# A change to a kernel

A Trainium2 kernel in raw Bass. Each change is traced through the code before it is run; then its result is given, and at the end why.

## The inputs

From the reference program:

~~~python
kernel_name = 'mk_decoder_preln_d2_seqx_r8_c7dfa6'
~~~

The reference program's inputs, by name, type and shape:

~~~text
x: float32 [32, 64, 128]
ctx_1024: float32 [32, 64, 128]
L0_attn_w_qkv: float32 [384, 128]
L0_attn_b_qkv: float32 [384]
L0_attn_ln_gamma: float32 [128]
L0_attn_ln_beta: float32 [128]
L0_xattn_w_q: float32 [128, 128]
L0_xattn_b_q: float32 [128]
L0_xattn_w_k: float32 [32, 128]
L0_xattn_b_k: float32 [32]
L0_xattn_w_v: float32 [32, 128]
L0_xattn_b_v: float32 [32]
L0_xattn_w_o: float32 [128, 128]
L0_xattn_b_o: float32 [128]
L0_ffn_gate_w: float32 [8, 128]
L0_ffn_lb_bias: float32 [8]
L0_ffn_expert_gate_w: float32 [8, 64, 128]
L0_ffn_expert_up_w: float32 [8, 64, 128]
L0_ffn_expert_down_w: float32 [8, 128, 64]
L0_ffn_shared_gate_w: float32 [128, 128]
L0_ffn_shared_up_w: float32 [128, 128]
L0_ffn_shared_down_w: float32 [128, 128]
L1_attn_Wkqv: float32 [16, 128, 264]
L1_attn_bkqv: float32 [16, 264]
L1_attn_Wp: float32 [128, 128]
L1_attn_bp: float32 [128]
L1_xattn_Wq: float32 [128, 128]
L1_xattn_bq: float32 [128]
L1_xattn_Wk: float32 [128, 128]
L1_xattn_bk: float32 [128]
L1_xattn_Wv: float32 [128, 128]
L1_xattn_bv: float32 [128]
L1_xattn_Wo: float32 [128, 128]
L1_xattn_bo: float32 [128]
L1_xattn_w1: float32 [64, 3]
L1_xattn_b1: float32 [64]
L1_xattn_w2: float32 [64, 64]
L1_xattn_b2: float32 [64]
L1_xattn_w3: float32 [1, 64]
L1_xattn_b3: float32 [1]
L1_ffn_w1: float32 [512, 128]
L1_ffn_conv_w: float32 [512, 1, 3]
L1_ffn_conv_b: float32 [512]
L1_ffn_w2: float32 [128, 512]
~~~

## The kernel

This version passes the check below. Parts that the changes do not touch are left out, as marked.

~~~python
from collections import namedtuple
from contextlib import ExitStack
import numpy as np
import concourse.bass as bass
from concourse import mybir
F32 = mybir.dt.float32
BF16 = mybir.dt.bfloat16
I32 = mybir.dt.int32
ALU = mybir.AluOpType
ACT = mybir.ActivationFunctionType
AX = mybir.AxisListType
B, S, D = 32, 64, 128
H, DH = 16, 8
P = 128
TILES = B * S // P
PAIRS = TILES // 2
TOK = 2 * P
PB = TOK // S
G = 4
HG = H // G
UNIT = 2 * HG * S
# ... lines 22 to 29 left out
PACKS = {
# ... lines 31 to 35 left out
    "D": [("D_wqT", H * D), ("D_wkT", H * D), ("D_wv", D), ("D_bq", H), ("D_bk", H), ("D_bv", D),
          ("D_wo", D), ("D_bo", D), ("D_causal", S)],
# ... lines 38 to 45 left out
    def __init__(self, sem, base=0):
        self.sem, self.base = sem, base
    def at(self, n):
        return self.base + (max(n, 0) if isinstance(n, int) else n)
def offsets():
    at, width = {}, {}
# ... lines 52 to 59 left out
def build(nc, x_in, ctx_in, packs_in, out):
    at, width = offsets()
    with ExitStack() as ctx:
        def sb(name, shape, dt=F32):
            return ctx.enter_context(nc.sbuf_tensor(name, shape, dt))
# ... lines 65 to 83 left out
        def w(name, rows=P):
            pack, o, n = at[name]
            return wt[pack][0:rows, o:o + n]
# ... lines 87 to 99 left out
        qT = sb("qT", [P, TOK])
# ... lines 101 to 120 left out
        big = sb("big", [P, TILES * H * S])
        kept = big[:].rearrange("p (t c) -> p t c", t=TILES)
        maps = big[:, FC * B * S:FC * B * S + H * D]
        hidden = big[:, 0:FC * B * S].rearrange("p (k n) -> p k n", k=FC)
        ksum = sb("ksum", [P, PB])
        bk64 = sb("bk64", [P, 1])
        ksb = sb("ksb", [P, PB, H])
        squares = sb("squares", [P, G, UNIT])
        esums = sb("esums", [P, 2, 2, H])
        feat = sb("feat", [P, 3, 2, H])
# ... lines 131 to 134 left out
        logt = sb("logt", [P, 2, H])
# ... lines 136 to 173 left out
        psT = [ctx.enter_context(nc.psum_tensor(f"psT{i}", [P, 512], F32)) for i in range(2)]
        psO = ctx.enter_context(nc.psum_tensor("psO", [P, 512], F32))
        psV = ctx.enter_context(nc.psum_tensor("psV", [P, 512], F32))
        tokensT = [xT, headsT]
        scorebank = [psS[0], psS[1], None]
        psK = ctx.enter_context(nc.psum_tensor("psK", [P, 512], F32))
        psQ = ctx.enter_context(nc.psum_tensor("psQ", [P, 512], F32))
        scorebank[2] = psQ
        hiddenbank = [psS[0], psS[1], psQ, psT[0], psT[1]]
        maskbank = [psS[0], psS[1], psT[0], psT[1]]
        downbank = [psV, psQ]
        psTb = [t[:, :].bitcast(BF16) for t in psT]
# ... lines 186 to 233 left out
        def pe_tokens_transposed(pe, a, j):
            n, s = a.n, a.s
            pe.wait_ge(n.normed.sem, n.normed.at(2 * j + 2))
            if a.wide:
                pe.wait_ge(s.q.sem, s.q.at(H * j))
            else:
                pe.wait_ge(s.k.sem, s.k.at(HG * j))
            if a is E1:
                pe.wait_ge(e.ksum.sem, e.ksum.at(j))
            for t in range(2):
                last = nc.tensor.transpose(psK[:, t * P:(t + 1) * P], xn[:, t, :], ident)
            last.then_inc(n.xT_ps.sem, 1)
        def pe_queries(pe, a, j):
            s = a.s
            pe.wait_ge(s.xT.sem, s.xT.at(j + 1))
            if a.wide:
                pe.wait_ge(s.pT.sem, s.pT.at(G * (j - 1)))
                pe.wait_ge(s.row.sem, s.row.at(j))
                for t in range(2):
                    o = psT[0][:, t * H:(t + 1) * H]
                    nc.tensor.matmul(o, xT[:, t * P:(t + 1) * P], rowq[:], start=True, stop=False)
                    last = nc.tensor.matmul(o, ones[:], biasprod[:], start=False, stop=True)
                last.then_inc(s.row_ps.sem, 1)
                return
            nc.tensor.matmul(psK[:, 0:TOK], w(a.w + "_wq"), xT[:], start=True, stop=True)
            if a.cross:
                pe.wait_ge(s.ctx.sem, s.ctx.at(16 * j + 16))
            nc.tensor.matmul(psK[:, TOK:2 * TOK], w(a.w + "_wk"), (cT if a.cross else xT)[:], start=True,
                             stop=True).then_inc(s.k_ps.sem, 1)
        def pe_front(pe, a, j):
            if a.queries:
                pe_tokens_transposed(pe, a, j)
                pe_queries(pe, a, j)
        def pe_value_projection(pe, a, j):
            s = a.s
            pe.wait_ge(s.v.sem, s.v.at(2 * j))
            if a.out_proj:
                pe.wait_ge(s.res.sem, s.res.at(j - 1))
            if a.cross:
                pe.wait_ge(s.vctx.sem, s.vctx.at(16 * j + 16))
            for b in range(PB):
                for e in range(2):
                    last = nc.tensor.matmul(psV[64 * e:64 * e + 64, b * 64:b * 64 + 64], (vT if a.cross else xT)[:, b * S:(b + 1) * S],
                                            w(a.w + "_wv")[:, 64 * e:64 * e + 64], start=True, stop=True)
            last.then_inc(s.v_ps.sem, 1)
        def act_tokens(act, a, j):
            n, s = a.n, a.s
            act.wait_ge(n.xT_ps.sem, n.xT_ps.at(j + 1))
            act.wait_ge(a.projected[0].sem, a.projected[0].at(a.projected[1] * j))
            if a.affine:
                nc.scalar.activation(xT[:], psK[:, 0:TOK], ACT.Identity, bias=w("beta"), scale=w("gamma")).then_inc(s.xT.sem, 1)
            else:
                nc.scalar.activation(xT[:], psK[:, 0:TOK], ACT.Copy).then_inc(s.xT.sem, 1)
        def act_queries(act, a, j, units=range(G)):
            s = a.s
            if isinstance(j, int) and j == 0:
                act.wait_ge(kb[a.st].sem, kb[a.st].at(2))
            act.wait_ge(s.k_ps.sem, s.k_ps.at(j + 1))
            for g in units:
# ... lines 293 to 301 stand in the diff
            act.wait_ge(s.scores.sem, s.scores.at(G * j))
            for h in range(HG):
                nc.scalar.activation(kx[:, h, :], psK[:, TOK:2 * TOK], ACT.Identity, bias=keybias[:, h:h + 1],
                                     scale=w("headmask")[:, h:h + 1]).then_inc(s.k.sem, 1)
        def dve_values(dve, a, j):
            s = a.s
            dve.wait_ge(s.v_ps.sem, s.v_ps.at(j + 1))
            dve.wait_ge(s.pv.sem, s.pv.at(G * j))
            v = psV[:, 0:PB * 64].rearrange("p (b q d) -> p b q d", b=PB, d=DH)
            bias = w(a.w + "_bv").rearrange("p (e q d) -> p e q d", e=2, d=DH)
            for e in range(2):
                r = slice(64 * e, 64 * e + 64)
                nc.vector.tensor_tensor(vbd[r, :, :, e, 0:DH], v[r, :, :, :], bc(bias[r, e, :, :], 1, PB),
                                        ALU.add).then_inc(s.v.sem, 1)
        def pe_scores(pe, a, j, units):
            s = a.s
            pe.wait_ge(s.q.sem, s.q.at(G * j + units[-1] + 1))
            pe.wait_ge(s.k.sem, s.k.at(HG * j + HG))
            pe.wait_ge(s.shift.sem, s.shift.at(G * j + max(units[-1] - 2, 0)))
            for g in units:
                for b in range(PB):
                    o = 64 * (b % 2)
                    last = nc.tensor.matmul(scorebank[g % 3][o:o + 64, (b // 2) * 256:(b // 2) * 256 + 256],
                                            qx[:, g, b * S:(b + 1) * S], kx[:, :, b * S:(b + 1) * S], start=True, stop=True)
                    if b == PB - 1:
                        last.then_inc(s.scores.sem, 1)
        def dve_rowmax(dve, a, j, g):
            s = a.s
            if a is E1 and g == 0:
                dve.wait_ge(e.kept.sem, e.kept.at(j))
            dve.wait_ge(s.scores.sem, s.scores.at(G * j + g + 1))
            nc.vector.tensor_reduce(rowmax[:, g, :, :].rearrange("p t h -> p (t h)"),
                                    scorebank[g % 3][:, :].rearrange("p (r m) -> p r m", m=S), AX.X, ALU.max).then_inc(s.rowmax.sem, 1)
        def dve_shift(dve, a, j, g):
            s = a.s
            dve.wait_ge(s.rowmax.sem, s.rowmax.at(G * j + g + 1))
            dve.wait_ge(s.exp.sem, s.exp.at(G * j + g - 3))
            if a is E1:
                dve.wait_ge(e_stored[g].sem, e_stored[g].at(16 * j))
            nc.vector.tensor_tensor(shifted[:, g, :].rearrange("p (r m) -> p r m", m=S),
                                    scorebank[g % 3][:, :].rearrange("p (r m) -> p r m", m=S),
                                    bc(rowmax[:, g, :, :].rearrange("p t h -> p (t h)"), 2, S), ALU.subtract).then_inc(s.shift.sem, 1)
        def act_exp(act, a, j, g):
            s = a.s
            act.wait_ge(s.shift.sem, s.shift.at(G * j + g + 1))
            if a is E2:
                nc.scalar.activation(tempered[:, g, :], tempered[:, g, :], ACT.Exp, scale=a.scale).then_inc(s.exp.sem, 1)
                return
            if a is E1:
                act.wait_ge(e.z.sem, e.z.at(G * j + g - 3))
                act.wait_ge(e.sq.sem, e.sq.at(G * j + g - 3))
            else:
                act.wait_ge(s.tr.sem, s.tr.at(G * j + g - 3))
            nc.scalar.activation(probs[:, g, :], shifted[:, g, :], ACT.Exp, scale=a.scale).then_inc(s.exp.sem, 1)
        def pe_transpose(pe, a, j, g):
            s = a.s
            pe.wait_ge(s.exp.sem, s.exp.at(G * j + g + 1))
            for k in range(4):
                last = nc.tensor.transpose(psT[a.tbank(g)][:, k * P:(k + 1) * P], a.p[:, g, k * P:(k + 1) * P], ident)
            last.then_inc(s.tr.sem, 1)
        def act_probsT(act, a, j, g):
            s = a.s
            act.wait_ge(s.tr.sem, s.tr.at(G * j + g + 1))
            nc.scalar.activation(probsT[:, g % 2, :, :].rearrange("p k n -> p (k n)"), psT[a.tbank(g)][:, :],
                                 ACT.Copy).then_inc(s.pT.sem, 1)
        def pe_values(pe, a, j, g):
            s = a.s
            if g == 0:
                pe.wait_ge(s.v.sem, s.v.at(2 * j + 2))
                pe.wait_ge(s.heads.sem, s.heads.at(j))
            pe.wait_ge(s.pT.sem, s.pT.at(G * j + g + 1))
            for t in range(2):
                for q in range(2):
                    hp = 2 * g + q
                    for b in range(2):
                        last = nc.tensor.matmul(O[64 * b:64 * b + 64, t, 2 * hp:2 * hp + 2, :],
                                                probsT[:, g % 2, 2 * t + q, 64 * b:64 * b + 64],
                                                vbd[:, 2 * t + b, hp, :, :], start=True, stop=True)
            last.then_inc(s.pv.sem, 1)
# ... lines 381 to 401 left out
        def pe_headsT(pe, a, j, more=True):
# ... lines 403 to 405 left out
            for t in range(2):
                last = nc.tensor.transpose(psV[:, TOK + t * P:TOK + (t + 1) * P], heads[:, t, :], ident)
            last.then_inc(s.headsT_ps.sem, 1)
        def pe_out(pe, a, j):
            s = a.s
            pe.wait_ge(s.headsT.sem, s.headsT.at(j + 1))
            for t in range(2):
                o = psV[:, TOK + t * D:TOK + (t + 1) * D]
                nc.tensor.matmul(o, headsT[:, t * P:(t + 1) * P], w(a.w + "_wo"), start=True, stop=False)
                last = nc.tensor.matmul(o, ones[0:1, 0:P], w(a.w + "_bo")[0:1, :], start=False, stop=True)
            last.then_inc(s.out_ps.sem, 1)
        def act_headsT(act, a, j):
# ... lines 418 to 420 left out
            nc.scalar.activation(headsT[:], psV[:, TOK:2 * TOK], ACT.Copy).then_inc(s.headsT.sem, 1)
        def dve_residual(dve, a, j):
            s = a.s
            if a.out_proj:
                dve.wait_ge(s.out_ps.sem, s.out_ps.at(j + 1))
                add = psV[:, TOK:2 * TOK].rearrange("p (t d) -> p t d", t=2)
# ... lines 427 to 430 left out
        slots = [psK[:, 0:TOK], psQ[:, 0:TOK], psT[1][:, 0:TOK]]
        def maps_dve(dve):
            nc.vector.tensor_tensor(biasprod[:], w("D_bq"), w("D_bk"), ALU.mult).then_inc(d.maps.sem, 1)
            dve.wait_ge(d.maps_ps.sem, d.maps_ps.at(1))
            nc.vector.tensor_copy(rowq[:], psV[:, 0:H]).then_inc(d.maps.sem, 1)
            nc.vector.tensor_copy(colq[:], psV[:, H:2 * H]).then_inc(d.maps.sem, 1)
        def maps_pe(pe):
            if "C" in STAGES:
                pe.wait_ge(c.res.sem, c.res.at(PAIRS))
            for h in range(H):
                col = slice(h * D, (h + 1) * D)
                nc.tensor.matmul(psV[:, h:h + 1], w("D_wqT")[:, col], w("D_bk")[:, h:h + 1], start=True, stop=True)
                last = nc.tensor.matmul(psV[:, H + h:H + h + 1], w("D_wkT")[:, col], w("D_bq")[:, h:h + 1], start=True, stop=True)
# ... lines 444 to 461 left out
        def pe_wide_scores(pe, a, j, g):
            s = a.s
            for h in range(HG * g, HG * g + HG):
# ... lines 465 to 469 left out
                for b in range(PB):
                    o, c = 64 * (b % 2), (b // 2) * 256 + (h % HG) * S
                    last = nc.tensor.matmul(psS[g % 2][o:o + 64, c:c + S], qh[:, h % 3, b * S:(b + 1) * S],
                                            xT[:, b * S:(b + 1) * S], start=True, stop=True)
                last.then_inc(s.scores.sem, 1)
        def act_wide_queries(act, a, j, heads_):
            s = a.s
            for h in heads_:
                act.wait_ge(s.q_ps.sem, s.q_ps.at(H * j + h + 1))
                act.wait_ge(s.scores.sem, s.scores.at(H * j + h - 2))
                nc.scalar.activation(qh[:, h % 3, :], slots[h % 3], ACT.Identity, bias=colq[:, h:h + 1]).then_inc(s.q.sem, 1)
        def act_rowterm(act, a, j):
# ... lines 482 to 484 left out
            nc.scalar.activation(rowterm[:].rearrange("p t h -> p (t h)"), psT[0][:, 0:2 * H], ACT.Copy).then_inc(s.row.sem, 1)
        def pool_cmask(pool, a, j):
            s = a.s
            pool.wait_ge(s.row.sem, s.row.at(j + 1))
            for g in range(G):
                pool.wait_ge(s.masked.sem, s.masked.at(G * j + g - 1))
                nc.gpsimd.tensor_tensor(cmask[:, g % 2, :].rearrange("p (t h m) -> p t h m", t=2, m=S),
                                        bc(bc(w("D_causal"), 1, HG), 1, 2),
                                        bc(rowterm[:, :, HG * g:HG * g + HG], 3, S), ALU.add).then_inc(s.cmask.sem, 1)
        def dve_wide_softmax(dve, a, j, g):
            s = a.s
            sh = shifted[:, g, :].rearrange("p (r m) -> p r m", m=S)
            mx = rowmax[:, g, :, :].rearrange("p t h -> p (t h)")
            dve.wait_ge(s.scores.sem, s.scores.at(H * j + HG * g + HG))
            dve.wait_ge(s.cmask.sem, s.cmask.at(G * j + g + 1))
            dve.wait_ge(s.exp.sem, s.exp.at(G * j + g - 3))
            nc.vector.tensor_tensor(shifted[:, g, :], psS[g % 2][:, :], cmask[:, g % 2, :], ALU.add).then_inc(s.masked.sem, 1)
            dve.wait_ge(s.masked.sem, s.masked.at(G * j + g + 1))
            nc.vector.tensor_reduce(mx, sh, AX.X, ALU.max).then_inc(s.rowmax.sem, 1)
            dve.wait_ge(s.rowmax.sem, s.rowmax.at(G * j + g + 1))
            nc.vector.tensor_tensor(sh, sh, bc(mx, 2, S), ALU.subtract).then_inc(s.shift.sem, 1)
        def dve_keysum(dve, a, j):
            s = a.s
            dve.wait_ge(s.k.sem, s.k.at(HG * j + HG))
            nc.vector.tensor_reduce(ksum[:], psK[:, TOK:2 * TOK].rearrange("p (b m) -> p b m", m=S), AX.X, ALU.add).then_inc(e.ksum.sem, 1)
            dve.wait_ge(e.ksum.sem, e.ksum.at(j + 1))
            dve.wait_ge(e.mean_ps.sem, e.mean_ps.at(j))
            nc.vector.scalar_tensor_tensor(out=ksb[:], in0=bc(ksum[:], 2, H), scalar=bk64[:], in1=bc(w("E_headblk"), 1, PB),
                                           op0=ALU.add, op1=ALU.mult).then_inc(e.ksb.sem, 1)
        def pe_means(pe, a, j):
            pe.wait_ge(e.ksb.sem, e.ksb.at(j + 1))
            pe.wait_ge(e.q.sem, e.q.at(j + 1))
            pe.wait_ge(e.logt.sem, e.logt.at(j))
            for b in range(PB):
                o = 64 * (b % 2)
                last = nc.tensor.matmul(psT[1][o:o + 64, (b // 2) * H:(b // 2 + 1) * H], qT[:, b * S:(b + 1) * S], ksb[:, b, :],
                                        start=True, stop=True)
            last.then_inc(e.mean_ps.sem, 1)
        def dve_means(dve, a, j):
            dve.wait_ge(e.mean_ps.sem, e.mean_ps.at(j + 1))
            dve.wait_ge(e.feat_ps.sem, e.feat_ps.at(j))
            nc.vector.tensor_scalar(feat[:, 0, :, :], psT[1][:, 0:2 * H].rearrange("p (t h) -> p t h", h=H),
                                    1.0 / S, None, ALU.mult).then_inc(e.mean.sem, 1)
        def act_squares(act, a, j, g):
            s = a.s
            act.wait_ge(s.exp.sem, s.exp.at(G * j + g + 1))
            act.wait_ge(e.z2.sem, e.z2.at(G * j + g - 3))
            nc.scalar.activation(squares[:, g, :], probs[:, g, :], ACT.Square).then_inc(e.sq.sem, 1)
        def dve_sums(dve, a, j, g):
            s = a.s
            h4 = slice(HG * g, HG * g + HG)
            if g == 0:
                dve.wait_ge(e.var.sem, e.var.at(j))
            dve.wait_ge(s.exp.sem, s.exp.at(G * j + g + 1))
            nc.vector.tensor_reduce(esums[:, 0, :, h4], probs[:, g, :].rearrange("p (t h m) -> p t h m", t=2, m=S), AX.X,
                                    ALU.add).then_inc(e.z.sem, 1)
            dve.wait_ge(e.sq.sem, e.sq.at(G * j + g + 1))
            nc.vector.tensor_reduce(esums[:, 1, :, h4], squares[:, g, :].rearrange("p (t h m) -> p t h m", t=2, m=S), AX.X,
                                    ALU.add).then_inc(e.z2.sem, 1)
        def dve_keep(dve, a, j):
            dve.wait_ge(a.s.rowmax.sem, a.s.rowmax.at(G * j + G))
            dve.wait_ge(e.feat_ps.sem, e.feat_ps.at(j))
            nc.vector.tensor_scalar(feat[:, 1, :, :].rearrange("p t (g h) -> p t g h", h=HG),
                                    rowmax[:].rearrange("p g t h -> p t g h"), 1.0, None, ALU.mult).then_inc(e.kept.sem, 1)
        def dve_kept_softmax(dve, a, j, g):
            s = a.s
            dve.wait_ge(e_stored[g].sem, e_stored[g].at(16 * j + 16))
            dve.wait_ge(e.over_t.sem, e.over_t.at(j + 1))
            dve.wait_ge(s.tr.sem, s.tr.at(G * j + g - 3))
            nc.vector.tensor_tensor(tempered[:, g, :].rearrange("p (t h m) -> p t h m", t=2, m=S),
                                    kept[:, bass.ds(2 * j, 2), g * 256:(g + 1) * 256].rearrange("p t (h m) -> p t h m", m=S),
                                    bc(half_over_t[:, :, HG * g:HG * g + HG], 3, S), ALU.mult).then_inc(s.shift.sem, 1)
        def dve_variance(dve, j, step):
# ... lines 558 to 565 left out
            else:
                dve.wait_ge(e.v.sem, e.v.at(3 * j + 3))
                dve.wait_ge(e.feat_ps.sem, e.feat_ps.at(j))
                nc.vector.tensor_scalar(feat[:, 2, :, :], z2, 1.0 / S, 1.0 / (S - 1), ALU.subtract, ALU.mult).then_inc(e.var.sem, 1)
        def dve_features(dve, j):
            dve.wait_ge(e.feat_ps.sem, e.feat_ps.at(j + 1))
            dve.wait_ge(e.h_ps.sem, e.h_ps.at(2 * j))
            nc.vector.tensor_copy(feats[:], psT[1][0:3, 0:PB * H]).then_inc(e.feats.sem, 1)
        def dve_log_t(dve, j):
            dve.wait_ge(e.logt_ps.sem, e.logt_ps.at(j + 1))
            dve.wait_ge(e.inv_t.sem, e.inv_t.at(j))
            nc.vector.tensor_scalar(logt[:], psT[1][:, 0:2 * H].rearrange("p (t h) -> p t h", h=H), w("E_b3"),
                                    float(np.log(0.1)), ALU.add, ALU.max).then_inc(e.logt.sem, 1)
            dve.wait_ge(e.logt.sem, e.logt.at(j + 1))
            nc.vector.tensor_scalar(logt[:], logt[:], float(np.log(10.0)), None, ALU.min).then_inc(e.clipped.sem, 1)
        def dve_over_t(dve, j):
            dve.wait_ge(e.inv_t.sem, e.inv_t.at(j + 1))
            dve.wait_ge(E2.s.shift.sem, E2.s.shift.at(G * j))
            nc.vector.tensor_scalar(half_over_t[:], over_t[:], 0.5, None, ALU.mult).then_inc(e.over_t.sem, 1)
        def pe_features(pe, j):
            pe.wait_ge(e.var.sem, e.var.at(j + 1))
            pe.wait_ge(e.kept.sem, e.kept.at(j + 1))
            pe.wait_ge(e.mean.sem, e.mean.at(j + 1))
            for b in range(2):
                for f in range(3):
                    last = nc.tensor.matmul(psT[1][0:3, b * 2 * H:(b + 1) * 2 * H], w("E_featsel")[:, 9 * b + 3 * f:9 * b + 3 * f + 3],
                                            feat[:, f, :, :].rearrange("p t h -> p (t h)"), start=(f == 0), stop=(f == 2))
            last.then_inc(e.feat_ps.sem, 1)
        def pe_network(pe, j, layer):
            if layer == 0:
                pe.wait_ge(e.feats.sem, e.feats.at(j + 1))
                nc.tensor.matmul(psT[1][:, 0:PB * H], w("E_w1", 3), feats[:], start=True, stop=True).then_inc(e.h_ps.sem, 1)
            elif layer == 1:
                pe.wait_ge(e.h.sem, e.h.at(2 * j + 1))
                nc.tensor.matmul(psT[1][:, 0:PB * H], w("E_w2"), hid1[:], start=True, stop=True).then_inc(e.h_ps.sem, 1)
            else:
                pe.wait_ge(e.h.sem, e.h.at(2 * j + 2))
                for b in range(2):
                    last = nc.tensor.matmul(psT[1][64 * b:64 * b + 64, 0:2 * H], w("E_w3"), hid2[:, b * 2 * H:(b + 1) * 2 * H],
                                            start=True, stop=True)
                last.then_inc(e.logt_ps.sem, 1)
        def act_network(act, j):
            act.wait_ge(e.h_ps.sem, e.h_ps.at(2 * j + 1))
            nc.scalar.activation(hid1[:], psT[1][:, 0:PB * H], ACT.Gelu, bias=w("E_b1")).then_inc(e.h.sem, 1)
            act.wait_ge(e.h_ps.sem, e.h_ps.at(2 * j + 2))
            act.wait_ge(e.logt_ps.sem, e.logt_ps.at(j))
            nc.scalar.activation(hid2[:], psT[1][:, 0:PB * H], ACT.Gelu, bias=w("E_b2")).then_inc(e.h.sem, 1)
        def act_inverse_t(act, j):
            act.wait_ge(e.clipped.sem, e.clipped.at(j + 1))
            act.wait_ge(e.over_t.sem, e.over_t.at(j))
            nc.scalar.activation(over_t[:], logt[:], ACT.Exp, scale=-1.0).then_inc(e.inv_t.sem, 1)
        def pe_hidden_tokens(pe, j):
            pe.wait_ge(cn.normed.sem, cn.normed.at(2 * j + 2))
            pe.wait_ge(c.xT.sem, c.xT.at(j))
            for t in range(2):
                last = nc.tensor.transpose(psK[:, t * P:(t + 1) * P], xn[:, t, :], ident)
# ... lines 622 to 635 left out
        def act_hidden_tokens(act, j, odd):
            act.wait_ge(cn.xT_ps.sem, cn.xT_ps.at(j + 1))
            act.wait_ge(c.gate_up.sem, c.gate_up.at(FC * (j - 1)))
            nc.scalar.activation(tokensT[odd][:], psK[:, 0:TOK], ACT.Copy).then_inc(c.xT.sem, 1)
# ... lines 640 to 698 left out
        def pe_choices(pe, j):
            pe.wait_ge(c.selp.sem, c.selp.at(j + 1))
            pe.wait_ge(c.selT.sem, c.selT.at(j))
            for t in range(2):
                last = nc.tensor.transpose(psK[0:E8, t * P:(t + 1) * P], selp[:, t, :], ident)
# ... lines 704 to 774 left out
        def pe_tokens(pe, j):
            pe.wait_ge(f.xq.sem, f.xq.at(2 * j + 2))
            pe.wait_ge(f.xs.sem, f.xs.at(3 * j))
            for t in range(2):
                last = nc.tensor.transpose(psK[:, t * P:(t + 1) * P], xi[:, t, :], ident)
            last.then_inc(fn.xT_ps.sem, 1)
        def act_shifts(act, j):
            act.wait_ge(fn.xT_ps.sem, fn.xT_ps.at(j + 1))
            act.wait_ge(f.h_ps.sem, f.h_ps.at(2 * j))
            src = psK[:, 0:TOK].rearrange("p (b m) -> p b m", m=S)
            for k in range(3):
                dst = xs[:, k, :].rearrange("p (b m) -> p b m", m=S)
                lo, hi = max(1 - k, 0), S - max(k - 1, 0)
# ... lines 788 to 820 left out
        def pe_second(pe, j, t):
# ... lines 822 to 828 left out
            for k in range(HC):
                last = nc.tensor.matmul(psV[:, t * D:(t + 1) * D], hT[:, t, k * P:(k + 1) * P], w2q[:, k * D:(k + 1) * D],
# ... lines 831 to 837 left out
        def dve_second_residual(dve, j, t):
# ... lines 839 to 842 left out
            nc.vector.scalar_tensor_tensor(out=tile, in0=psV[:, t * D:(t + 1) * D], scalar=outstep[:, t:t + 1], in1=tile,
                                           op0=ALU.mult, op1=ALU.add).then_inc(f.res.sem, 1)
        def dve_norm_stats(dve, a, j):
            n = a.n0 if a.affine else a.n
            norm_stats(dve, n, j, tile_of(x, j), a.n.rstd, j)
# ... lines 848 to 851 left out
        def dve_norm_apply(dve, a, j):
            norm_apply(dve, a.n, j, (lambda t: xm[:, t, :]) if a.affine else tile_of(x, j), xn, a.n.xT_ps, j)
        def dve_norm(dve, a, j):
            dve_norm_stats(dve, a, j)
            if a.affine:
                dve_norm_plain(dve, a, j)
            dve_norm_apply(dve, a, j)
# ... lines 859 to 872 left out
        def tempered_sync(sp):
            def step(i):
                if within(i, 0, PAIRS - 1):
                    sp.wait_ge(E1.s.k_ps.sem, E1.s.k_ps.at(i + 1))
                    sp.dma_start(cT[:], ctx_in[:, bass.ds((i + 1) * TOK, TOK)]).then_inc(E1.s.ctx.sem, 16)
                if within(i, 0, PAIRS):
                    sp.wait_ge(E2.s.v_ps.sem, E2.s.v_ps.at(i))
                    sp.dma_start(vT[:], ctx_in[:, bass.ds(i * TOK, TOK)]).then_inc(E2.s.vctx.sem, 16)
# ... lines 881 to 893 left out
        def over_bodies(eng, step, ahead=2):
# ... lines 895 to 897 left out
            for i in range(PAIRS - ahead, PAIRS):
                step(i, tokens=False, scores=i < PAIRS - 1)
        def attention_pe(pe, a):
            def step(i, before=True, tokens=True, scores=True):
                before = before and a.out_proj
                queries, tokens = scores and a.queries, tokens and a.queries
                if before:
                    pe_headsT(pe, a, i - 1)
                if queries:
                    pe_scores(pe, a, i + 1, (0,))
                pe_transpose(pe, a, i, 0)
                if before:
                    pe_out(pe, a, i - 1)
                if queries:
                    pe_scores(pe, a, i + 1, (1,))
                pe_transpose(pe, a, i, 1)
                if queries:
                    pe_scores(pe, a, i + 1, (2,))
                if scores:
                    pe_value_projection(pe, a, i + 1)
                if tokens:
                    pe_tokens_transposed(pe, a, i + 2)
                pe_values(pe, a, i, 0)
                if queries:
                    pe_scores(pe, a, i + 1, (3,))
                if tokens:
                    pe_queries(pe, a, i + 2)
                pe_transpose(pe, a, i, 2)
                pe_values(pe, a, i, 1)
                pe_transpose(pe, a, i, 3)
                pe_values(pe, a, i, 2)
                pe_values(pe, a, i, 3)
            def wide_step(i, before=True, tokens=True, scores=True):
# ... lines 931 to 934 left out
                for g in range(G):
                    pe_transpose(pe, a, i, g)
                    if before and g == 1:
                        pe_out(pe, a, i - 1)
# ... lines 939 to 942 left out
                    if scores and g == 3:
                        pe_value_projection(pe, a, i + 1)
                    if tokens and g == 3:
                        pe_tokens_transposed(pe, a, i + 2)
                    pe_values(pe, a, i, g)
                if tokens:
                    pe_queries(pe, a, i + 2)
# ... lines 950 to 957 left out
            elif a.queries:
                pe_scores(pe, a, 0, (0, 1, 2))
                pe_scores(pe, a, 0, (3,))
            pe_value_projection(pe, a, 0)
            pe_front(pe, a, 1)
            over_bodies(pe, wide_step if a.wide else step)
            if a.out_proj:
                pe_headsT(pe, a, PAIRS - 1, more=False)
                pe_out(pe, a, PAIRS - 1)
        def attention_act(act, a):
            def front(i):
                if a.queries:
                    act_tokens(act, a, i)
                    if a.wide:
                        act_rowterm(act, a, i)
                    else:
                        act_queries(act, a, i)
                        act_keys(act, a, i)
            def step(i, before=True, tokens=True, scores=True):
                tokens = tokens and a.queries
                if before and a.out_proj:
                    act_headsT(act, a, i - 1)
                act_probsT(act, a, i, 0)
                act_probsT(act, a, i, 1)
                if tokens:
                    act_tokens(act, a, i + 2)
                if scores:
                    act_exp(act, a, i + 1, 0)
                if tokens:
                    act_queries(act, a, i + 2, (0, 1))
                act_probsT(act, a, i, 2)
                act_probsT(act, a, i, 3)
                if tokens:
                    act_keys(act, a, i + 2)
                    act_queries(act, a, i + 2, (2, 3))
                if scores:
                    act_exp(act, a, i + 1, 1)
                    act_exp(act, a, i + 1, 2)
                    act_exp(act, a, i + 1, 3)
            def wide_step(i, before=True, tokens=True, scores=True):
                for g in range(G):
                    if scores:
                        act_wide_queries(act, a, i + 1, range(HG * g, HG * g + 2))
                    act_probsT(act, a, i, g)
                    if before and g == 1:
                        act_headsT(act, a, i - 1)
                    if scores:
                        act_wide_queries(act, a, i + 1, range(HG * g + 2, HG * g + 3))
                        if g:
                            act_exp(act, a, i + 1, g - 1)
                        act_wide_queries(act, a, i + 1, range(HG * g + 3, HG * g + HG))
                if tokens:
                    front(i + 2)
                if scores:
                    act_exp(act, a, i + 1, 3)
# ... lines 1013 to 1017 left out
            for g in range(G):
                if g == 3:
                    front(1)
                act_exp(act, a, 0, g)
# ... lines 1022 to 1024 left out
        def bias_copies(dve, a):
            nc.vector.tensor_scalar(querybias[:], w("groupmask"), w(a.w + "_bq"), None, ALU.mult).then_inc(kb[a.st].sem, 1)
            nc.vector.tensor_scalar(keybias[:], w("headmask"), w(a.w + "_bk"), None, ALU.mult).then_inc(kb[a.st].sem, 1)
        def attention_dve(dve, a):
            def softmax(i, after_first, after_second, residual):
# ... lines 1030 to 1036 left out
                elif a.queries:
# ... lines 1038 to 1040 left out
                    dve_shift(dve, a, i, 0)
                    after_first()
                    dve_rowmax(dve, a, i, 2)
                    dve_shift(dve, a, i, 1)
                    dve_rowmax(dve, a, i, 3)
                    dve_shift(dve, a, i, 2)
                    after_second()
                    dve_shift(dve, a, i, 3)
                else:
                    dve_kept_softmax(dve, a, i, 0)
                    after_first()
                    dve_kept_softmax(dve, a, i, 1)
                    dve_kept_softmax(dve, a, i, 2)
                    dve_kept_softmax(dve, a, i, 3)
            def step(i, before=True, tokens=True, scores=True):
                tokens = tokens and a.queries
# ... lines 1057 to 1059 left out
                def after_first():
                    if tokens and a.affine:
                        dve_norm_plain(dve, a, i + 3)
                    elif tokens and a.wide:
                        dve_norm_apply(dve, a, i + 2)
                    if not a.queries:
                        residual(i - 1)
                def after_second():
                    if tokens and not a.wide:
                        dve_norm_apply(dve, a, i + 3)
                    if a.wide:
                        residual(i - 1)
                if tokens:
                    dve_norm_stats(dve, a, i + (2 if a.wide else 3))
# ... lines 1074 to 1113 left out
            else:
                over_pairs(pool, step, PAIRS)
        def within(i, lo, hi):
            return lo <= i < hi if isinstance(i, int) else True
        def over_tempered(eng, step, last=PAIRS - 2):
            for i in range(3):
                step(i)
            with eng.Fori(3, last) as i:
                step(i)
            for i in range(last, PAIRS + 3):
                step(i)
# ... lines 1125 to 1170 stand in the diff
            def step(i):
                first, mlp, second, output = within(i, 0, PAIRS), within(i, 1, PAIRS + 1), within(i, 2, PAIRS + 2), within(i, 3, PAIRS + 3)
                tokens = within(i, 0, PAIRS - 1)
                def unit(g):
                    if first:
                        act_exp(act, E1, i, g)
                        act_squares(act, E1, i, g)
# ... lines 1178 to 1260 stand in the diff
            dve_keysum(dve, E1, 0)
            over_tempered(dve, step)
            dve.wait_ge(E2.s.res.sem, E2.s.res.at(PAIRS))
        def over_twos(eng, step):
            step(0, 0)
            step(1, 1)
            with eng.Fori(1, PAIRS // 2 - 1) as i:
                step(2 * i, 0)
                step(2 * i + 1, 1)
            step(PAIRS - 2, 0)
# ... lines 1271 to 1291 left out
        def experts_act(act):
# ... lines 1293 to 1297 left out
            def choices_copy(j):
                act.wait_ge(c.sel_ps.sem, c.sel_ps.at(j + 1))
                act.wait_ge(c.mask_ps.sem, c.mask_ps.at(4 * j))
                nc.scalar.activation(selT[:], psK[0:E8, 0:TOK], ACT.Copy).then_inc(c.selT.sem, 1)
# ... lines 1302 to 1306 left out
        def experts_dve(dve):
            def hidden_step(j, norm=True):
                dve_logits(dve, j)
                dve_hidden(dve, j, (0, 1, 2))
                if norm:
# ... lines 1312 to 1322 left out
            hidden_step(PAIRS - 2, norm=False)
            hidden_step(PAIRS - 1, norm=False)
# ... lines 1325 to 1372 left out
        def convolved_dve(dve):
# ... lines 1374 to 1377 left out
            def step(i, norm=True):
                dve_bias(dve, i + 1, 0)
                dve_second_residual(dve, i, 0)
                if norm:
# ... lines 1382 to 1394 left out
            step(PAIRS - 3, norm=False)
            step(PAIRS - 2, norm=False)
# ... lines 1397 to 1403 left out
        E1 = attention("E1", wst="E", cross=True, values=False, out_proj=False)
        E2 = attention("E2", wst="E", cross=True, queries=False, scale=1.0, guard=True)
        e = sems("E", "q bk64 ksum ksb mean_ps mean sq z z2 kept var feat_ps feats h_ps h logt_ps logt clipped inv_t over_t v "
# ... lines 1407 to 1410 left out
        mapbank = [psS[0], psS[1], psT[0], psT[1]]
# ... lines 1412 to 1462 left out
        def _(dve):
            dve.wait_ge(load.x.sem, load.x.at(16))
            dve.wait_ge(init.pool.sem, init.pool.at(6))
            for p in STAGES:
# ... lines 1467 to 1475 left out
                elif p == "E":
                    nc.vector.tensor_scalar(bk64[:], w("E_bk"), float(S), None, ALU.mult).then_inc(e.bk64.sem, 1)
# ... lines 1478 to 1499 left out
def layouts(i):
# ... lines 1501 to 1510 left out
        return np.repeat(v, P, axis=0)
# ... lines 1512 to 1527 left out
        return np.repeat(a, 4, axis=1).reshape(P, *a.shape[3:])
# ... lines 1529 to 1546 left out
    c.update({
# ... lines 1548 to 1551 left out
        "D_causal": np.where(np.arange(S)[None, :] <= (r % S)[:, None], 0.0, -1e30).astype(f),
    })
    featsel = np.zeros((P, 2, 3, 3), f)
    for b in range(2):
        for n, v in enumerate((1 / S / DH ** 0.5, 1 / S / DH ** 0.5, 1 / S)):
# ... lines 1557 to 1568 left out
def kernel(**inputs):
# ... lines 1570 to 1574 left out
    arrays = {
        "x_tiles": np.ascontiguousarray(i["x"].reshape(TILES, P, D).transpose(1, 0, 2).reshape(P, TILES * D)),
        "ctx_T": np.ascontiguousarray(i["ctx_1024"].reshape(B * S, D).T),
# ... lines 1578 to 1586 left out
    return got.reshape(P, TILES, D).transpose(1, 0, 2).reshape(B, S, D)
~~~

## The check

Each version is built for the chip and then run in the instruction-level simulator with its race detector on. The run must end, and the outputs must be finite and agree with the reference within bounds. A version can fail by a data race, a semaphore race, a deadlock, NaN or inf, wrong values, a read of memory that it has not written, or a refusal by the build. The simulator fills memory that was never written with NaN and refuses most reads of bytes that still belong to an earlier tile. The race detector takes semaphore waits and drains, with what follows from them, as order. Queue order serves between TensorE's matmuls and transposes, except in the row-tile case below; on another engine it does not order a compute instruction's write after an earlier compute instruction's read, whatever the distance. It also counts as data races, when nothing orders them, two engines on one PSUM bank and 32-partition quadrant, reads included; two matmuls from different row tiles of one tiling mode into one bank and quadrant; and two Pool instructions in which different Q7 cores both read or both write the same 16 partitions, the cores being counted from each operand's start partition. A wait on an engine's compute instruction covers its earlier compute instructions. Most reads of SBUF or PSUM bytes last written under another tensor's name are refused, padding included.

## Change 1, to the kernel above

~~~diff
--- before.py
+++ after.py
@@ -293,9 +293,9 @@
                 act.wait_ge(s.scores.sem, s.scores.at(G * j + g - 3))
                 nc.scalar.activation(qx[:, g, :], psK[:, 0:TOK], ACT.Identity, bias=querybias[:, g:g + 1],
                                      scale=w("groupmask")[:, g:g + 1]).then_inc(s.q.sem, 1)
-            if a is E1:
-                act.wait_ge(e.mean_ps.sem, e.mean_ps.at(j))
-                nc.scalar.activation(qT[:], psK[:, 0:TOK], ACT.Identity, bias=w(a.w + "_bq")).then_inc(e.q.sem, 1)
+        def act_plain_queries(act, a, j):
+            act.wait_ge(e.mean_ps.sem, e.mean_ps.at(j))
+            nc.scalar.activation(qT[:], psK[:, 0:TOK], ACT.Identity, bias=w(a.w + "_bq")).then_inc(e.q.sem, 1)
         def act_keys(act, a, j):
             s = a.s
             act.wait_ge(s.k_ps.sem, s.k_ps.at(j + 1))
@@ -1125,46 +1125,47 @@
         def tempered_pe(pe):
             def step(i):
                 first, mlp, second, output = within(i, 0, PAIRS), within(i, 1, PAIRS + 1), within(i, 2, PAIRS + 2), within(i, 3, PAIRS + 3)
+                tokens = within(i, 0, PAIRS - 1)
                 if first:
                     pe_scores(pe, E1, i, (0,))
+                if tokens:
+                    pe_tokens_transposed(pe, E1, i + 1)
                 if output:
                     pe_headsT(pe, E2, i - 3, more=within(i, 3, PAIRS + 2))
-                if mlp:
-                    pe_features(pe, i - 1)
                 if first:
                     pe_scores(pe, E1, i, (1,))
+                if tokens:
+                    pe_queries(pe, E1, i + 1)
+                if first:
+                    pe_scores(pe, E1, i, (2,))
                 if output:
                     pe_out(pe, E2, i - 3)
                 if second:
                     pe_transpose(pe, E2, i - 2, 0)
+                if mlp:
+                    pe_features(pe, i - 1)
+                    pe_value_projection(pe, E2, i - 1)
                 if first:
-                    pe_scores(pe, E1, i, (2,))
-                if mlp:
-                    pe_value_projection(pe, E2, i - 1)
-                    pe_network(pe, i - 1, 0)
+                    pe_scores(pe, E1, i, (3,))
                 if second:
                     pe_values(pe, E2, i - 2, 0)
                     pe_transpose(pe, E2, i - 2, 1)
-                if first:
-                    pe_scores(pe, E1, i, (3,))
-                if within(i, 0, PAIRS - 1):
-                    pe_tokens_transposed(pe, E1, i + 1)
+                if mlp:
+                    pe_network(pe, i - 1, 0)
+                if second:
+                    pe_values(pe, E2, i - 2, 1)
+                    pe_transpose(pe, E2, i - 2, 2)
                 if mlp:
                     pe_network(pe, i - 1, 1)
                 if second:
-                    pe_values(pe, E2, i - 2, 1)
-                    pe_transpose(pe, E2, i - 2, 2)
-                if within(i, 0, PAIRS - 1):
-                    pe_queries(pe, E1, i + 1)
+                    pe_values(pe, E2, i - 2, 2)
+                    pe_transpose(pe, E2, i - 2, 3)
                 if mlp:
                     pe_network(pe, i - 1, 2)
                 if second:
-                    pe_values(pe, E2, i - 2, 2)
-                    pe_transpose(pe, E2, i - 2, 3)
+                    pe_values(pe, E2, i - 2, 3)
                 if first:
                     pe_means(pe, E1, i)
-                if second:
-                    pe_values(pe, E2, i - 2, 3)
             pe_front(pe, E1, 0)
             over_tempered(pe, step)
         def tempered_act(act):
@@ -1178,83 +1179,104 @@
                 if second:
                     act_exp(act, E2, i - 2, 0)
                     act_exp(act, E2, i - 2, 1)
+                if tokens:
+                    act_tokens(act, E1, i + 1)
                 if output:
                     act_headsT(act, E2, i - 3)
+                if tokens:
+                    act_queries(act, E1, i + 1, (0, 1))
                 if second:
                     act_probsT(act, E2, i - 2, 0)
-                    act_exp(act, E2, i - 2, 2)
-                    act_exp(act, E2, i - 2, 3)
-                    act_probsT(act, E2, i - 2, 1)
                 unit(0)
                 if tokens:
-                    act_tokens(act, E1, i + 1)
+                    act_queries(act, E1, i + 1, (2,))
+                    act_keys(act, E1, i + 1)
+                    act_queries(act, E1, i + 1, (3,))
+                if second:
+                    act_exp(act, E2, i - 2, 2)
+                    act_probsT(act, E2, i - 2, 1)
+                unit(1)
+                if second:
+                    act_exp(act, E2, i - 2, 3)
                 if mlp:
                     act_network(act, i - 1)
                 if second:
                     act_probsT(act, E2, i - 2, 2)
-                if tokens:
-                    act_queries(act, E1, i + 1)
-                    act_keys(act, E1, i + 1)
-                if mlp:
-                    act_inverse_t(act, i - 1)
-                unit(1)
                 unit(2)
                 if second:
                     act_probsT(act, E2, i - 2, 3)
                 unit(3)
+                if mlp:
+                    act_inverse_t(act, i - 1)
+                if tokens:
+                    act_plain_queries(act, E1, i + 1)
             act_tokens(act, E1, 0)
             act_queries(act, E1, 0)
+            act_plain_queries(act, E1, 0)
             act_keys(act, E1, 0)
             over_tempered(act, step)
         def tempered_dve(dve):
             def step(i):
                 first, mlp, second, output = within(i, 0, PAIRS), within(i, 1, PAIRS + 1), within(i, 2, PAIRS + 2), within(i, 3, PAIRS + 3)
                 norm = within(i, 0, PAIRS - 2)
-                for k in range(4):
+                def temper(g):
                     if second:
-                        dve_kept_softmax(dve, E2, i - 2, k)
+                        dve_kept_softmax(dve, E2, i - 2, g)
+                def variance(k):
                     if mlp:
                         dve_variance(dve, i - 1, k)
-                if norm:
-                    dve_norm_stats(dve, E1, i + 2)
+                temper(0)
+                variance(0)
+                temper(1)
+                variance(1)
                 if first:
                     dve_rowmax(dve, E1, i, 0)
+                variance(2)
+                if first:
                     dve_rowmax(dve, E1, i, 1)
+                variance(3)
+                if first:
+                    dve_shift(dve, E1, i, 0)
                 if output:
                     dve_residual(dve, E2, i - 3)
-                if first:
-                    dve_shift(dve, E1, i, 0)
-                if mlp:
-                    dve_features(dve, i - 1)
+                temper(2)
                 if first:
                     dve_rowmax(dve, E1, i, 2)
                     dve_shift(dve, E1, i, 1)
-                if norm:
-                    dve_norm_apply(dve, E1, i + 2)
+                temper(3)
                 if first:
                     dve_sums(dve, E1, i, 0)
                     dve_rowmax(dve, E1, i, 3)
                     dve_shift(dve, E1, i, 2)
+                if mlp:
+                    dve_features(dve, i - 1)
+                if first:
                     dve_shift(dve, E1, i, 3)
+                if norm:
+                    dve_norm_stats(dve, E1, i + 2)
+                if first:
+                    dve_sums(dve, E1, i, 1)
+                if norm:
+                    dve_norm_apply(dve, E1, i + 2)
+                if first:
+                    dve_sums(dve, E1, i, 2)
                 if mlp:
                     dve_log_t(dve, i - 1)
-                    dve_over_t(dve, i - 1)
                 if first:
-                    dve_sums(dve, E1, i, 1)
-                    dve_means(dve, E1, i)
-                if within(i, 0, PAIRS - 1):
-                    dve_keysum(dve, E1, i + 1)
-                if first:
-                    dve_sums(dve, E1, i, 2)
+                    dve_sums(dve, E1, i, 3)
+                    dve_keep(dve, E1, i)
                 if second:
                     dve_reciprocal(dve, E2, i - 2)
                 if mlp:
                     dve_values(dve, E2, i - 1)
                 if second:
                     dve_heads(dve, E2, i - 2)
+                if mlp:
+                    dve_over_t(dve, i - 1)
+                if within(i, 0, PAIRS - 1):
+                    dve_keysum(dve, E1, i + 1)
                 if first:
-                    dve_sums(dve, E1, i, 3)
-                    dve_keep(dve, E1, i)
+                    dve_means(dve, E1, i)
             bias_copies(dve, E1)
             dve_norm(dve, E1, 0)
             dve_norm(dve, E1, 1)
~~~

### Trace

1. Hunks in order.
- `act_queries` loses the E1 tail that writes `qT` from `psK[:, 0:TOK]`. That becomes `act_plain_queries`, with the same wait on `e.mean_ps` and the same increment of `e.q`.
- `tempered_pe`: `pe_tokens_transposed` and `pe_queries` for i+1 move to the front of the step (bank psK). Features, value projection, network and E2 values/transposes are reordered (psT, psV, O).
- `tempered_act`: tokens and queries move forward, and `act_keys` now sits between queries (2,) and (3,). `act_inverse_t` and then `act_plain_queries(i + 1)` close the step. The prologue keeps plain queries before keys.
- `tempered_dve`: tempering and variance are interleaved with rowmax and shift. `dve_over_t`, `dve_keysum(i + 1)` and `dve_means` go to the end.

2. Does the new order hang in trip 0? PE `pe_scores(0,(0,))` needs q≥1, k≥4, shift≥0, all met by the prologue. `pe_tokens_transposed(1)` needs normed≥4, k≥4 and ksum≥1, all from prologues. `pe_queries(1)` needs xT≥2, which is ACT's `act_tokens(1)`, near the front of its step. `pe_scores(0,(3,))` needs shift≥1, from `dve_shift(0,0)`, which follows rowmax 0 and 1. ACT `act_keys(1)` waits `s.scores.at(4)`, which that gives. Units 1 to 3 then follow shifts 2 to 4. `pe_means(0)` needs ksb≥1 and e.q≥1 (prologues), so e.mean_ps reaches 1, and both `act_plain_queries(1)` and `dve_means(0)` run. Trip 0 completes.

3. Trips 1 and 2 for a hang. In trip 1 `pe_network(0,0)` needs feats≥1: `dve_features(0)` stands behind `dve_shift(1,2)`, which needs scores already issued on PE. ACT `act_network(0)` stands after unit(1), whose shift precedes `dve_features`. `pe_means(1)` needs logt≥1: `dve_log_t(0)` stands behind `dve_sums(1,2)`, and unit(2) follows `act_network`, so that drains. In trip 2 `pe_values(E2,0,1)` needs pT≥2. That `act_probsT` stands after `act_exp(E2,0,2)` (temper 2) and after keys, whose scores≥12 come from `pe_scores(2,(3,))`, ahead of the values. `pe_values(E2,0,2)` needs pT≥3, behind `act_network`, whose second layer is issued on PE before it. No cycle appears in the printed lines. The hidden waits inside `dve_variance`, `dve_reciprocal` and `dve_heads` are left out.

4. psK columns 0:256 are read by ACT (`act_queries`, and `qT`) and rewritten by `pe_tokens_transposed(j)`. The E1 guard there is `pe.wait_ge(s.k.sem, s.k.at(HG * j))` plus `e.ksum.at(j)`. Before the change all ACT query reads of pair j-1 preceded `act_keys(j-1)`, so a wait on k covered them. Which reads now come after keys? Queries unit 3 and the plain queries.

5. Unit 3 first. In ACT step 0, `act_queries(1,(3,))` follows `act_keys(1)`. PE's `pe_tokens_transposed(2)` in step 1 needs ksum≥2, raised by `dve_keysum(1)`. On DVE that follows `dve_sums(0,3)`, which waited `e.sq.at(4)`, from ACT unit(3), later in ACT's order than queries unit 3. A wait on an engine's compute instruction covers its earlier compute instructions, so this read is ordered. In later trips `dve_sums` and `dve_over_t` close it in the same way.

6. Is the `qT` read ordered before that transpose as well? `act_plain_queries(1)` is the last ACT instruction of step 0. Its result is announced only by `e.q` (to 2), and the only printed wait on e.q is in `pe_means`: `pe.wait_ge(e.q.sem, e.q.at(j + 1))`. For value 2 that is `pe_means(1)`, at the end of PE step 1. The transpose for pair 2 stands near the front of PE step 1, after only:
- `pe_scores(1,(0,))`: q≥5, k≥8, shift≥4, all from ACT or DVE work ahead of the plain queries;
- its own waits normed≥6, k≥8, ksum≥2. `dve_norm_apply(2)` and `dve_keysum(1)` both sit in DVE step 0.

`act_plain_queries(1)` itself waits `e.mean_ps.at(1)`, raised by `pe_means(0)`, the last PE instruction of step 0. It therefore starts after that point, with PE free to go on to the transpose. ACT reads psK[:, 0:256] of pair 1 while PE overwrites it with pair 2, and nothing orders the two. In a middle trip i the pair is `act_plain_queries(i)` against `pe_tokens_transposed(i+1)`; `dve_over_t(i-2)` ahead of keysum waits inv_t, which is one ACT instruction before the plain queries, so it still falls short.

7. The same bank has a second, earlier partner. `dve_keysum(1)` reads `psK[:, TOK:2 * TOK]`. psK is [P, 512] fp32, so 512 × 4 = 2048 bytes, exactly one bank, and both halves lie in it on all four quadrants. The Trainium skill's PSUM page says that two engines on one bank and quadrant collide, reads against reads included, whatever the columns. The reduce waits only k≥8 (`s.k.at(HG * j + HG)`). Its wait on `e.mean_ps.at(j)` comes after the reduce, before `scalar_tensor_tensor`. `act_plain_queries(1)` waits mean_ps≥1, and `pe_means(0)` needs ksb≥1, q≥1 and logt≥0, none of which comes from `dve_keysum(1)`. So the DVE and ACT reads are unordered in either direction. In the passing code ACT's plain queries preceded keys, and k≥8 ordered them.

8. Could a DVE wait ahead of the reduce cover the plain queries? In trip 0 the latest ACT event it takes is sq≥4, from unit(3), just ahead of the plain queries. `dve_over_t` does not run in trip 0. The waits in `dve_reciprocal`, `dve_values` and `dve_heads` belong to later trips.

9. Other places, briefly. `pe_queries(i+1)` writes psK after xT from `act_tokens(i+1)`, which follows the plain queries of i on ACT, so that write is ordered. psT[1]: `pe_features(i-1)` waits `e.mean.at(i)`, so `dve_means(i-1)` has read the means before they are overwritten. `qT` itself is rewritten after mean_ps≥j, so `pe_means` has finished its read.

10. Weighing: the unordered accesses to psK between `act_plain_queries(1)` and both `dve_keysum(1)` and `pe_tokens_transposed(2)` follow from the printed waits and do not depend on timing. No hang comes before them. Wrong `qT` values could follow, but the race should be reported first. The forecast is a data race on psK.

Verdict before the run: it fails with a data race (chance of passing: 4 in 100).

### Result

The version failed with a data race.

~~~text
PsumBankConflict: PSUM bank conflict (core 0): DVE READ(psK) and the earlier Activation READ(psK) both use PSUM bank 6, partitions 0-31, and nothing orders them: the earlier instruction is Activation instruction #585 and engine DVE is only synchronized with Activation instructions through #584.
Prior Instruction I-1507 : ACT Activation wait:S[E_mean_ps]>=1 out=[dt.float32@qT_set:[[256, 128], [1, 256]]] in=[dt.float32@psK_set:[[512, 128], [1, 256]], dt.float32@w_E_set+384:[[1127, 128], [1, 1]], 1, 0] func=ActivationFunctionType.Identity  update:S[E_q]++1
Current Instruction I-3602 : DVE TensorReduce wait:S[k]>=72 out=[dt.float32@ksum_set:[[4, 128], [1, 4]]] in=[dt.float32@psK_set+256:[[512, 128], [64, 4], [1, 64]]] op=AluOpType.add axis=AxisListType.X  update:S[E_ksum]++1
~~~

## Trying a fix

Steps 6 and 7 found it: instruction #585 is the ACT write of `qT` for pair 1 reading `psK`, beyond #584 known to DVE, whose `ksum` reduce waits only `S[k]>=72`. The repair must put `e.q` before the reduce; `e.ksum` then also orders `pe_tokens_transposed(2)`.

~~~diff
--- before.py
+++ after.py
@@ -507,4 +507,5 @@
             s = a.s
             dve.wait_ge(s.k.sem, s.k.at(HG * j + HG))
+            dve.wait_ge(e.q.sem, e.q.at(j + 1))
             nc.vector.tensor_reduce(ksum[:], psK[:, TOK:2 * TOK].rearrange("p (b m) -> p b m", m=S), AX.X, ALU.add).then_inc(e.ksum.sem, 1)
             dve.wait_ge(e.ksum.sem, e.ksum.at(j + 1))
~~~

The wait orders the ACT read before the DVE reduce, and `e.ksum` carries that order to the next transpose. The risk is a deadlock: `act_plain_queries(i + 1)` needs `pe_means(i)`, which needs `dve_keysum(i)` and `dve_log_t(i - 1)`, both ahead of `dve_keysum(i + 1)`. `dve_means(i)` is needed only by the next step. The prologue raises `e.q` before the keys. Left-out waits or another hidden race remain the main doubt. Chance of passing: 88 in 100.

The patched version passed the check.

The pass confirms that waiting for `e.q` before the reduce removes the reported conflict and adds no deadlock; the patched version was not run on a chip. The patch cures the fault and keeps the moved plain queries. It gives up starting the key sum while the last ACT read is pending. "must put `e.q` before the reduce" is too strong: a wait on `e.ksum` before the plain queries of each step and one on `e.q` before the transpose would order both pairs. The prologue's plain queries could not take that wait, since `dve_keysum(0)` needs the keys that stand behind them on ACT; there the wait on `s.k` already orders the read.

## Why change 1 failed

The rule that decides the case is that two engines on one PSUM bank and quadrant conflict when nothing orders them, reads included; it stands in the Trainium skill's PSUM page and in the check. Before the change the read into `qT` stood ahead of `act_keys`, so the wait on `s.k` covered it.

A chip is exposed: that page measures overlapping ScalarE and VectorE reads there raising an error and mostly returning wrong data. This kernel's overlap on a chip was not run.

The trace in hindsight. Step 7 decided it, naming the reported pair; step 8 placed DVE's last covered ACT event at unit(3), just ahead of the plain queries.

Step 6's other pair, `act_plain_queries(1)` against `pe_tokens_transposed(2)`, was not reported, and no run shows it alone. The patched version does not have it: that transpose waits `e.ksum.at(j)`, and the keysum before it now waits `e.q`.

Step 3's finding of no cycle covered only the printed lines, not the left-out waits in `dve_variance`, `dve_reciprocal` and `dve_heads`. The failing run settles only that it reached keysum of pair 1. The patched version ran to the end with those waits and the same step order, so they close no cycle there.

To carry over. When a PSUM read is moved behind the instruction whose semaphore others wait on, list every access by another engine to that bank and quadrant, readers of other columns included, and check that each is ordered against the moved read. Either it waits, directly or through other waits, on the read or on a later compute instruction or drain of the read's engine, or the read waits in the same way on it.
